# A change to a kernel

A Trainium2 kernel in Tile for eight cores. Each change is traced through the code before it is run; then its result is given, and at the end why.

## The inputs

From the reference program:

~~~python
kernel_name = 'mk_adj_ffn_d1_adj_r2_b4e8ac'
~~~

The reference program's inputs, by name, type and shape, before any split over the cores:

~~~text
x: bfloat16 [128, 64, 128]
adj: bfloat16 [128, 64, 64]
L0_gnn_W_rel: bfloat16 [128, 128]
L0_gnn_b_rel: bfloat16 [128]
L0_gnn_W_root: bfloat16 [128, 128]
L0_gnn_ln_gamma: bfloat16 [128]
L0_gnn_ln_beta: bfloat16 [128]
L0_ffn_Wg: bfloat16 [8, 128]
L0_ffn_bg: bfloat16 [8]
L0_ffn_W1: bfloat16 [8, 512, 128]
L0_ffn_b1: bfloat16 [8, 512]
L0_ffn_W2: bfloat16 [8, 128, 512]
L0_ffn_b2: bfloat16 [8, 128]
~~~

## The kernel

This version passes the check below.

~~~python
from contextlib import ExitStack
from concourse import bass, mybir
from concourse.masks import make_identity
FP32 = mybir.dt.float32
BF16 = mybir.dt.bfloat16
ALU = mybir.AluOpType
ACTF = mybir.ActivationFunctionType
AX = mybir.AxisListType
P = 128
NT = 8
G = 4
TPG = 2
GT = TPG * P
E = 8
HC = 4
EPS = 1e-5
def input_shard_spec():
    ax = ("core_a", "core_b", "hbm")
    return {
        "x": (ax, None, None),
        "adj": (ax, None, None),
        "L0_ffn_W1": (ax, None, None),
        "L0_ffn_W2": (ax, None, None),
        "L0_ffn_b1": (ax, None),
    }
def kernel(tc, ins, outs):
    nc = tc.nc
    with ExitStack() as ctx:
        ctx.enter_context(tc.manual_schedule())
        const = ctx.enter_context(tc.sbuf_pool(name="const", bufs=1))
        work = ctx.enter_context(tc.sbuf_pool(name="work", bufs=2))
        small = ctx.enter_context(tc.sbuf_pool(name="small", bufs=2))
        hpool = ctx.enter_context(tc.sbuf_pool(name="hpool", bufs=9))
        ps_up = ctx.enter_context(tc.psum_pool(name="ps_up", bufs=4))
        ps_acc = ctx.enter_context(tc.psum_pool(name="ps_acc", bufs=2))
        ps_m = ctx.enter_context(tc.psum_pool(name="ps_m", bufs=2))
        dram = ctx.enter_context(tc.tile_pool(name="dram", bufs=1, space=bass.MemoryType.DRAM))
        x_sb = const.tile([P, NT, P], BF16, name="x_sb")
        gb = const.tile([P, 2], BF16, name="gb")
        wcat = const.tile([P, 2, P], BF16, name="wcat")
        adj_sb = const.tile([P, NT, P], BF16, name="adj_sb")
        w1n = const.tile([P, HC, P], BF16, name="w1n")
        w2n = const.tile([P, P, HC], BF16, name="w2n")
        pad = const.tile([P, 4, P], BF16, name="pad")
        wg_sb = const.tile([E, P + 1], BF16, name="wg_sb")
        eps_t = const.tile([P, 2], FP32, name="eps_t")
        gbf = const.tile([P, 2], FP32, name="gbf")
        wgp = const.tile([P, 2, P], BF16, name="wgp")
        wgd = const.tile([E, P], FP32, name="wgd")
        wgT = const.tile([P, 2, E], BF16, name="wgT")
        ident = const.tile([P, P], BF16, name="ident")
        adjT = const.tile([P, NT, P], BF16, name="adjT")
        b1n = const.tile([P, HC], BF16, name="b1n")
        w1p = const.tile([P, HC, P], BF16, name="w1p")
        w1s = const.tile([P, HC * P], BF16, name="w1s")
        w2s = const.tile([P, HC * P], BF16, name="w2s")
        wT1 = const.tile([P, E, HC * P], BF16, name="wT1")
        wT2 = const.tile([P, E, HC * P], BF16, name="wT2")
        zt_bufs = [const.tile([P, 2 + 2 * (k == 2), P], BF16, name=f"zb{k}") for k in range(3)]
        cc_bufs = [const.tile([P, 2 + 2 * (k == 2), P], BF16, name=f"cb{k}") for k in range(3)]
        xv = ins["x"][:, :, :].flatten().rearrange("(t p d) -> p t d", p=P, d=P)
        av = ins["adj"][:, :, :].rearrange("(t b) i j -> b i t j", b=2)
        mine = const.tile([P, NT, P], BF16, name="mine")
        every = [const.tile([P, 8, 2 if g < 3 else 1, P], BF16, name=f"every{g}") for g in range(G + 1)]
        cc = ctx.enter_context(tc.collective(replica_groups=[list(range(8))],
                                             shared_outs=[ev[:] for ev in every] + [wT1[:], wT2[:]], sems=G + 3))
        zero = const.tile([P, 4, P], BF16, name="zero")
        nc.sync.dma_start(out=x_sb[:, 0:2, :], in_=xv[:, 0:2, :])
        nc.scalar.dma_start(out=w1n[:], in_=ins["L0_ffn_W1"][0].rearrange("(p c) d -> p c d", c=HC))
        make_identity(nc, ident[:])
        nc.gpsimd.dma_start(out=gb[:, 0:1], in_=ins["L0_gnn_ln_gamma"][:].unsqueeze(1))
        nc.gpsimd.dma_start(out=gb[:, 1:2], in_=ins["L0_gnn_ln_beta"][:].unsqueeze(1))
        nc.gpsimd.dma_start(out=wg_sb[:, 0:P], in_=ins["L0_ffn_Wg"][:, :])
        nc.gpsimd.dma_start(out=wg_sb[:, P:P + 1], in_=ins["L0_ffn_bg"][:].unsqueeze(1))
        nc.vector.memset(zero[:], 0.0)
        nc.vector.memset(pad[:], 0.0)
        nc.vector.memset(adj_sb[:], 0.0)
        nc.vector.memset(pad[0:1, 0, :], 1.0)
        nc.vector.memset(eps_t[:, 0:1], EPS)
        nc.vector.memset(eps_t[:, 1:2], EPS * EPS)
        nc.vector.memset(wgp[:], 0.0)
        for k in range(2):
            nc.vector.memset(zt_bufs[k][:], 1.0)
            nc.vector.memset(cc_bufs[k][:], 0.0)
        nc.scalar.dma_start(out=x_sb[:, 2:4, :], in_=xv[:, 2:4, :])
        nc.scalar.preload_act_table_set("natural_log_exp_and_others")
        nc.sync.dma_start(out=b1n[:], in_=ins["L0_ffn_b1"][0].rearrange("(p c) -> p c", c=HC))
        nc.sync.dma_start(out=w2n[:], in_=ins["L0_ffn_W2"][0].rearrange("d (p c) -> d p c", c=HC))
        nc.sync.dma_start(out=adj_sb[0:64, :, 0:64], in_=av[0])
        nc.sync.dma_start(out=adj_sb[64:128, :, 64:128], in_=av[1])
        nc.sync.dma_start(out=wcat[:, 0, :], in_=ins["L0_gnn_W_rel"][:, :])
        nc.sync.dma_start(out=wcat[:, 1, :], in_=ins["L0_gnn_W_root"][:, :])
        nc.sync.dma_start(out=pad[0:1, 1, :], in_=ins["L0_gnn_b_rel"][:].unsqueeze(0))
        nc.sync.dma_start(out=x_sb[:, 4:NT, :], in_=xv[:, 4:NT, :])
        nc.sync.dma_start(out=pad[0:E, 2, :], in_=ins["L0_ffn_b2"][:, :])
        nc.gpsimd.tensor_copy(gbf[:], gb[:])
        nc.gpsimd.tensor_tensor(out=w1p[:, :, 0:P - 1], in0=w1n[:, :, 0:P - 1],
                                in1=w1n[:, :, P - 1:P].to_broadcast([P, HC, P - 1]), op=ALU.subtract)
        nc.gpsimd.tensor_copy(w1p[:, :, P - 1:P], b1n[:].unsqueeze(2))
        def warm(n):
            w = ps_up.tile([P, 4, P], FP32, name="pup")
            for _ in range(n):
                nc.tensor.matmul(w[:], lhsT=zero[:, 0, :], rhs=zero[:], start=True, stop=True)
        warm(7)
        def prep_gate_a():
            nc.vector.tensor_scalar(out=wgd[:], in0=wg_sb[:, 0:P], scalar1=wg_sb[:, P - 1:P], scalar2=None,
                                    op0=ALU.subtract)
            nc.vector.tensor_copy(wgd[:, P - 1:P], wg_sb[:, P:P + 1])
            nc.vector.tensor_copy(wgp[0:E, 0, :], wgd[:])
            nc.vector.tensor_tensor(out=wgp[0:E, 1, :], in0=wgd[:], in1=wgp[0:E, 0, :], op=ALU.subtract)
        def prep_gate_b():
            pwg = ps_up.tile([P, 2, P], BF16, name="pup")
            nc.tensor.transpose(pwg[:, 0, :], wgp[:, 0, :], ident[:])
            nc.tensor.transpose(pwg[:, 1, :], wgp[:, 1, :], ident[:])
            nc.vector.tensor_copy(wgT[:], pwg[:, :, 0:E])
        def prep_adj(t0, n, eng):
            pa = ps_up.tile([P, n, P], BF16, name="pup")
            for k in range(n):
                nc.tensor.transpose(pa[:, k, :], adj_sb[:, t0 + k, :], ident[:])
            if eng:
                nc.scalar.copy(adjT[:, t0:t0 + n, :], pa[:])
            else:
                nc.vector.tensor_copy(adjT[:, t0:t0 + n, :], pa[:])
        load = {"a": 0.0, "v": 0.0}
        def ld(a=0.0, v=0.0):
            load["a"] += a
            load["v"] += v
        def evac_copy(dst, src, eng=None):
            if eng is None:
                eng = "a" if load["a"] + 0.48 <= load["v"] + 0.35 else "v"
            if eng == "a":
                ld(a=0.48)
                nc.scalar.copy(dst, src)
            else:
                ld(v=0.35)
                nc.vector.tensor_copy(dst, src)
        def prep_w2(eng):
            pw = ps_up.tile([P, HC, P], BF16, name="pup")
            for c in range(HC):
                nc.tensor.transpose(pw[:, c, :], w2n[:, :, c], ident[:])
            evac_copy(w2s[:], pw[:].rearrange("p c q -> p (c q)"), eng)
        def prep_w1(eng):
            pw = ps_up.tile([P, HC, P], BF16, name="pup")
            for c in range(HC):
                nc.tensor.transpose(pw[:, c, :], w1p[:, c, :], ident[:])
            evac_copy(w1s[:], pw[:].rearrange("p c q -> p (c q)"), eng)
        def ln_stats(src, n, tag):
            st = small.tile([P, n, 6], FP32, name="st" + tag)
            mv = small.tile([P, n, 2], FP32, name="mv" + tag)
            for t in range(n):
                nc.vector.bn_stats(out=st[:, t, :], in_=src[:, t, :])
            for t in range(n):
                nc.vector.bn_aggr(out=mv[:, t, :], in_=st[:, t, :])
            return mv
        def front(k, t0, n, res):
            sfx = str(n)
            psA, nmA = (ps_acc, "acc") if k == 1 else (ps_m, "pm")
            psB, nmB = (ps_up, "pup") if k == 1 else (ps_m, "pm")
            early = nc.vector if k == 0 else nc.gpsimd
            xg = x_sb[:, t0:t0 + n, :]
            mv = ln_stats(xg, n, "a" + sfx)
            ld(v=0.28 * n)
            yield
            if k == 2:
                yield
            ld(a=0.7)
            lnv = small.tile([P, 2, n], FP32, name="lnv" + sfx)
            rr = small.tile([P, 2, n], FP32, name="rr" + sfx)
            nc.scalar.activation(lnv[:, 1, :], mv[:, :, 1], ACTF.Ln, bias=eps_t[:, 1:2], scale=1.0 + EPS)
            nc.scalar.activation(rr[:, 1, :], lnv[:, 1, :], ACTF.Exp, scale=-0.5)
            nc.scalar.activation(lnv[:, 0, :], mv[:, :, 1], ACTF.Ln, bias=eps_t[:, 0:1], scale=1.0)
            nc.scalar.activation(rr[:, 0, :], lnv[:, 0, :], ACTF.Exp, scale=-0.5)
            yield
            hn = work.tile([P, n, P], BF16, name="hn" + sfx)
            for t in range(n):
                nc.vector.tensor_scalar(out=hn[:, t, :], in0=xg[:, t, :], scalar1=mv[:, t, 0:1],
                                        scalar2=rr[:, 1, t:t + 1], op0=ALU.subtract, op1=ALU.mult)
            if k == 2:
                ld(v=0.9)
                yield
            yield
            pt = psA.tile([P, n, P], BF16, name=nmA)
            for t in range(n):
                nc.tensor.transpose(pt[:, t, :], hn[:, t, :], ident[:])
            yield
            ld(a=0.2 + 0.11 * n)
            hT = work.tile([P, n, P], BF16, name="hT" + sfx)
            if k == 0:
                nc.vector.tensor_scalar(out=hT[:], in0=pt[:], scalar1=gbf[:, 0:1], scalar2=gbf[:, 1:2], op0=ALU.mult, op1=ALU.add)
            else:
                nc.scalar.activation(hT[:], pt[:], ACTF.Identity, bias=gbf[:, 1:2], scale=gbf[:, 0:1])
            yield
            ab = small.tile([P, 3, n], FP32, name="ab" + sfx)
            early.tensor_scalar(out=ab[:, 0, :], in0=rr[:, 0, :], scalar1=1.0, scalar2=1.0, op0=ALU.mult, op1=ALU.add)
            if k == 0:
                nc.vector.scalar_tensor_tensor(out=ab[:, 2, :], in0=rr[:, 0, :], scalar=-1.0, in1=mv[:, :, 0], op0=ALU.mult, op1=ALU.mult)
            else:
                nc.gpsimd.tensor_tensor(out=ab[:, 1, :], in0=rr[:, 0, :], in1=mv[:, :, 0], op=ALU.mult)
                nc.gpsimd.tensor_scalar(out=ab[:, 2, :], in0=ab[:, 1, :], scalar1=-1.0, scalar2=0.0, op0=ALU.mult, op1=ALU.add)
            s = work.tile([P, n, P], FP32, name="s" + sfx)
            for t in range(n):
                early.tensor_scalar(out=s[:, t, :], in0=xg[:, t, :], scalar1=ab[:, 0, t:t + 1],
                                    scalar2=ab[:, 2, t:t + 1], op0=ALU.mult, op1=ALU.add)
            yield
            pu = psA.tile([P, n, P], FP32, name=nmA)
            for t in range(n):
                nc.tensor.matmul(pu[:, t, :], lhsT=hT[:, t, :], rhs=wcat[:, 0, :], start=(t == 0), stop=(t == n - 1))
            pc = psA.tile([P, n, P], FP32, name=nmA)
            for t in range(n):
                nc.tensor.matmul(pc[:, t, :], lhsT=hT[:, t, :], rhs=wcat[:, 1, :], start=(t == 0), stop=False)
            for t in range(n):
                nc.tensor.matmul(pc[:, t, :], lhsT=pad[:, 0, :], rhs=pad[:, 1, :], start=False, stop=False)
            yield
            ld(a=0.05 + 0.11 * n)
            u = work.tile([P, n, P], BF16, name="u" + sfx)
            nc.scalar.copy(u[:], pu[:])
            yield
            for t in range(n):
                nc.tensor.matmul(pc[:, t, :], lhsT=adjT[:, t0 + t, :], rhs=u[:, t, :], start=False, stop=(t == n - 1))
            yield
            y = work.tile([P, n, P], FP32, name="y" + sfx, bufs=2)
            nc.vector.scalar_tensor_tensor(out=y[:], in0=pc[:], scalar=0.0, in1=s[:], op0=ALU.max, op1=ALU.add)
            mv2 = ln_stats(y, n, "b" + sfx)
            ld(v=0.43 * n)
            yield
            if k == 2:
                yield
            ld(a=0.3)
            ln2 = small.tile([P, n], FP32, name="ln2" + sfx)
            nc.scalar.activation(ln2[:], mv2[:, :, 1], ACTF.Ln, bias=eps_t[:, 0:1], scale=1.0)
            r2 = small.tile([P, n], FP32, name="r2" + sfx)
            nc.scalar.activation(r2[:], ln2[:], ACTF.Exp, scale=-0.5)
            yield
            z = zt_bufs[k]
            for t in range(n):
                nc.vector.tensor_scalar(out=z[:, t, 0:P - 1], in0=y[:, t, 0:P - 1], scalar1=mv2[:, t, 0:1],
                                        scalar2=r2[:, t:t + 1], op0=ALU.subtract, op1=ALU.mult)
            ld(v=0.26 * n)
            if k == 2:
                yield
            yield
            pz = psB.tile([P, n, P], BF16, name=nmB)
            for t in range(n):
                nc.tensor.transpose(pz[:, t, :], z[:, t, :], ident[:])
            yield
            ld(a=0.05 + 0.11 * n)
            zT = work.tile([P, n * P], BF16, name="zT" + sfx)
            nc.scalar.copy(zT[:], pz[:].rearrange("p t q -> p (t q)"))
            for j in range(n // 2):
                res[j]["zT"] = zT[:, j * GT:(j + 1) * GT]
                res[j]["y"] = y[:, 2 * j:2 * j + 2, :]
            yield
            pg = psB.tile([P, n, E], FP32, name=nmB)
            for t in range(n):
                for j in range(2):
                    nc.tensor.matmul(pg[:, t, :], lhsT=zT[:, t * P:(t + 1) * P], rhs=wgT[:, j, :],
                                     start=(t == 0 and j == 0), stop=(t == n - 1 and j == 1))
            yield
            ld(v=0.35)
            mx = small.tile([P, n, 8], FP32, name="mx" + sfx)
            for t in range(n):
                nc.vector.max(out=mx[:, t, :], in_=pg[:, t, :])
            dd = small.tile([P, n, E], FP32, name="dd" + sfx)
            nc.vector.tensor_tensor(out=dd[:], in0=pg[:], in1=mx[:, :, 0:1].to_broadcast([P, n, E]), op=ALU.subtract)
            mk = small.tile([P, n, E], FP32, name="mk" + sfx)
            nc.vector.tensor_tensor(out=mk[:], in0=pg[:], in1=mx[:, :, 1:2].to_broadcast([P, n, E]), op=ALU.is_ge)
            yield
            ex = small.tile([P, n, E], FP32, name="ex" + sfx)
            nc.scalar.activation(ex[:], dd[:], ACTF.Exp)
            yield
            ld(v=0.4)
            em = small.tile([P, n, E], FP32, name="em" + sfx)
            nc.vector.tensor_tensor(out=em[:], in0=ex[:], in1=mk[:], op=ALU.mult)
            sm = small.tile([P, n], FP32, name="sm" + sfx)
            nc.vector.reduce_sum(out=sm[:], in_=em[:], axis=AX.X)
            rs = small.tile([P, n], FP32, name="rs" + sfx)
            nc.vector.reciprocal(rs[:], sm[:])
            c = cc_bufs[k]
            if k == 0:
                c32 = small.tile([P, n, E], FP32, name="c32" + sfx)
                nc.vector.tensor_tensor(out=c32[:], in0=em[:], in1=rs[:].unsqueeze(2).to_broadcast([P, n, E]), op=ALU.mult)
                nc.vector.tensor_copy(c[:, :, 0:E], c32[:])
                res[0]["c"] = c32
            else:
                nc.vector.tensor_tensor(out=c[:, :, 0:E], in0=em[:], in1=rs[:].unsqueeze(2).to_broadcast([P, n, E]), op=ALU.mult)
            yield
            pct = ps_up.tile([P, n, P], BF16, name="pup")
            for t in range(n):
                nc.tensor.transpose(pct[:, t, :], c[:, t, :], ident[:])
            yield
            ld(v=0.2)
            cT = work.tile([P, n * P], BF16, name="cT" + sfx)
            nc.vector.tensor_copy(cT[:], pct[:].rearrange("p t q -> p (t q)"))
            for j in range(n // 2):
                res[j]["cT"] = cT[:, j * GT:(j + 1) * GT]
            yield
            if k > 0:
                cd = dram.tile([E, n * P], BF16, name=f"cd{k}")
                nc.sync.dma_start(out=cd[:], in_=cT[0:E, :])
                for j in range(n // 2):
                    cbc = work.tile([P, E, GT], BF16, name="cbc", bufs=3)
                    for q in range(2):
                        nc.sync.dma_start(out=cbc[:, 4 * q:4 * q + 4, :],
                                          in_=cd[4 * q:4 * q + 4, j * GT:(j + 1) * GT].partition_broadcast(P))
                    res[j]["cbc"] = cbc
                yield
        def scale_z(g, k):
            r = res[g]
            load["v"] += 0.34
            if k == 0:
                r["zc"] = work.tile([P, E, GT], BF16, name="zc")
            nc.vector.tensor_tensor(out=r["zc"][:, 2 * k:2 * k + 2, :], in0=r["zT"].unsqueeze(1).to_broadcast([P, 2, GT]),
                                    in1=r["cbc"][:, 2 * k:2 * k + 2, :], op=ALU.mult)
        def relu_evac(dst, src):
            if load["a"] + 0.48 <= load["v"] + 0.6:
                ld(a=0.48)
                nc.scalar.activation(dst, src, ACTF.Relu)
            else:
                ld(v=0.6)
                nc.vector.tensor_scalar(out=dst, in0=src, scalar1=0.0, scalar2=None, op0=ALU.max)
        def up(e, rhs):
            h = hpool.tile([P, HC, GT], BF16, name="h")
            for j in range(2):
                pu = ps_up.tile([P, 2, GT], FP32, name="pup")
                for c in range(2):
                    nc.tensor.matmul(pu[:, c, :], lhsT=wT1[:, e, (2 * j + c) * P:(2 * j + c + 1) * P], rhs=rhs, start=(c == 0), stop=(c == 1))
                relu_evac(h[:, 2 * j:2 * j + 2, :], pu[:])
            return h
        def up1(e, rhs):
            h = hpool.tile([P, HC, P], BF16, name="h1")
            pu = ps_up.tile([P, HC, P], FP32, name="pup")
            for c in range(HC):
                nc.tensor.matmul(pu[:, c, :], lhsT=wT1[:, e, c * P:(c + 1) * P], rhs=rhs, start=(c == 0), stop=(c == HC - 1))
            relu_evac(h[:], pu[:])
            return h
        def ffn0(r):
            hs = {}
            accs = work.tile([P, TPG, P], FP32, name="accs", bufs=1)
            def down(e):
                pd = ps_acc.tile([P, TPG, P], FP32, name="acc")
                for c in range(HC):
                    for t in range(TPG):
                        nc.tensor.matmul(pd[:, t, :], lhsT=hs[e][:, c, t * P:(t + 1) * P], rhs=wT2[:, e, c * P:(c + 1) * P],
                                         start=(c == 0 and t == 0), stop=(c == HC - 1 and t == TPG - 1))
                prev = r["y"] if e == 0 else accs
                load["v"] += 0.55
                for t in range(TPG):
                    nc.vector.scalar_tensor_tensor(out=accs[:, t, :], in0=pd[:, t, :], scalar=r["c"][:, t, e:e + 1],
                                                   in1=prev[:, t, :], op0=ALU.mult, op1=ALU.add)
            for e in range(E):
                hs[e] = up(e, r["zT"])
                yield
                if e >= 2:
                    down(e - 2)
                    yield
            down(E - 2)
            yield
            down(E - 1)
            pb = ps_acc.tile([P, TPG, P], FP32, name="acc")
            for t in range(TPG):
                nc.tensor.matmul(pb[:, t, :], lhsT=r["cT"][:, t * P:(t + 1) * P], rhs=pad[:, 2, :], start=(t == 0), stop=(t == TPG - 1))
            nc.vector.tensor_tensor(out=mine[:, 0:TPG, :], in0=pb[:], in1=accs[:], op=ALU.add)
            yield
        def ffn(t0, n, r, j0):
            accs = ps_acc.tile([P, n, P], FP32, name="acc")
            zc = r["zc"]
            hs = {}
            def down(e):
                for c in range(HC):
                    for t in range(n):
                        nc.tensor.matmul(accs[:, t, :], lhsT=hs[e][:, c, t * P:(t + 1) * P], rhs=wT2[:, e, c * P:(c + 1) * P],
                                         start=False, stop=(e == E - 1 and c == HC - 1 and t == n - 1))
            lag = 2 if n == 2 else 3
            for e in range(E):
                rhs = zc[:, e, j0 * P:(j0 + n) * P]
                hs[e] = up(e, rhs) if n == 2 else up1(e, rhs)
                if e == 1:
                    for t in range(n):
                        nc.tensor.matmul(accs[:, t, :], lhsT=r["cT"][:, (j0 + t) * P:(j0 + t + 1) * P], rhs=pad[:, 2, :],
                                         start=(t == 0), stop=False)
                yield
                if e >= lag:
                    down(e - lag)
                    yield
            for e in range(E - lag, E):
                down(e)
                yield
            nc.vector.tensor_tensor(out=mine[:, t0:t0 + n, :], in0=accs[:], in1=r["y"][:, j0:j0 + n, :], op=ALU.add)
            ld(v=0.1 + 0.13 * n)
            yield
        def step(gen, n=1):
            for _ in range(n):
                if next(gen, "end") == "end":
                    return False
            return True
        res = [{} for _ in range(G)]
        f = [front(0, 0, 2, res[0:1]), front(1, 2, 2, res[1:2]), front(2, 4, 4, res[2:4])]
        V, PL = nc.vector, nc.gpsimd
        step(f[0], 2)
        step(f[1], 2)
        step(f[0], 2)
        prep_w1("a")
        winc = [0, 0]
        winc[0] = cc.remote_dma_broadcast_einops(wT1[:], w1s[:], remote_sem=cc.sems[G + 1], repeat="R p f -> S p R f")
        prep_adj(0, 2, 1)
        step(f[1], 2)
        step(f[0], 1)
        step(f[0], 2)
        step(f[0], 1)
        prep_w2("a")
        winc[1] = cc.remote_dma_broadcast_einops(wT2[:], w2s[:], remote_sem=cc.sems[G + 2], repeat="R p f -> S p R f")
        step(f[1], 2)
        nc.gpsimd.memset(zt_bufs[2][:], 1.0)
        nc.gpsimd.memset(cc_bufs[2][:], 0.0)
        step(f[0], 1)
        prep_adj(2, 2, 1)
        step(f[1], 2)
        warm(2)
        step(f[0], 1)
        step(f[1], 1)
        warm(3)
        step(f[0], 1)
        prep_gate_a()
        step(f[0], 2)
        prep_gate_b()
        step(f[0], 1)
        step(f[1], 1)
        warm(1)
        step(f[0], 2)
        step(f[1], 1)
        cc.wait_inc(cc.sems[G + 1], winc[0], acquire=[wT1[:]])
        cc.wait_inc(cc.sems[G + 2], winc[1], acquire=[wT2[:]])
        load["a"] = load["v"] = 0.0
        ov = outs[0][:, :, :].flatten().rearrange("(r t p d) -> p r t d", r=8, t=NT, p=P)
        chunks = [(0, 2), (2, 2), (4, 2), (6, 1), (7, 1)]
        inc = {}
        def send(j):
            t0, n = chunks[j]
            inc[j] = cc.remote_dma_broadcast_einops(every[j][:], mine[:, t0:t0 + n, :],
                                                    remote_sem=cc.sems[j], repeat="R p t d -> S p R t d")
        def store(j):
            t0, n = chunks[j]
            cc.wait_inc(cc.sems[j], inc[j], acquire=[every[j][:]])
            for t in range(n):
                nc.sync.dma_start(out=ov[:, :, t0 + t, :], in_=every[j][:, :, t, :])
        k = 0
        fg = ffn0(res[0])
        while step(fg):
            if k < 2:
                step(f[0])
            step(f[1])
            if k >= 1:
                step(f[2])
            if k == 3:
                prep_adj(4, 4, 1)
                ld(a=0.48)
            if k == 5:
                step(f[0], 2)
            k += 1
        step(f[1], 100)
        scale_z(1, 0)
        scale_z(1, 1)
        for i, (t0, n) in enumerate(chunks[1:], 1):
            g = min(i, 3)
            fg = ffn(t0, n, res[g], i - g)
            k = 0
            while step(fg):
                step(f[2])
                if i < 4 and k in (0, 3):
                    scale_z(g, 2 + k // 3)
                if i < 3 and k in (10, 12):
                    scale_z(i + 1, (k - 10) // 2)
                if k == 2:
                    send(i - 1)
                if k == 10:
                    store(i - 1)
                k += 1
        send(G)
        store(G)
~~~

## The check

Each version is built for the chip and then run in the instruction-level simulator with its race detector on. The run must end, and the outputs must be finite and agree with the reference within bounds. A version can fail by a data race, a semaphore race, a deadlock, NaN or inf, wrong values, a read of memory that it has not written, or a refusal by the build. The simulator fills memory that was never written with NaN and refuses most reads of bytes that still belong to an earlier tile. Tile gives a tile its slot at its first write; tiles of one tag take their slots in the order in which the code first writes them, while other ready work may be reordered; a deadlock over slots is found when the kernel is built.

## Change 1, to the kernel above

~~~diff
--- before.py
+++ after.py
@@ -50,6 +50,7 @@
         wgT = const.tile([P, 2, E], BF16, name="wgT")
         ident = const.tile([P, P], BF16, name="ident")
         adjT = const.tile([P, NT, P], BF16, name="adjT")
+        sel = const.tile([P, E, P], BF16, name="sel")
         b1n = const.tile([P, HC], BF16, name="b1n")
         w1p = const.tile([P, HC, P], BF16, name="w1p")
         w1s = const.tile([P, HC * P], BF16, name="w1s")
@@ -78,6 +79,8 @@
         nc.vector.memset(pad[0:1, 0, :], 1.0)
         nc.vector.memset(eps_t[:, 0:1], EPS)
         nc.vector.memset(eps_t[:, 1:2], EPS * EPS)
+        mhalf = const.tile([P, 4], FP32, name="mhalf")
+        nc.vector.memset(mhalf[:], -0.5)
         nc.vector.memset(wgp[:], 0.0)
         for k in range(2):
             nc.vector.memset(zt_bufs[k][:], 1.0)
@@ -94,20 +97,21 @@
         nc.sync.dma_start(out=x_sb[:, 4:NT, :], in_=xv[:, 4:NT, :])
         nc.sync.dma_start(out=pad[0:E, 2, :], in_=ins["L0_ffn_b2"][:, :])
         nc.gpsimd.tensor_copy(gbf[:], gb[:])
-        nc.gpsimd.tensor_tensor(out=w1p[:, :, 0:P - 1], in0=w1n[:, :, 0:P - 1],
-                                in1=w1n[:, :, P - 1:P].to_broadcast([P, HC, P - 1]), op=ALU.subtract)
-        nc.gpsimd.tensor_copy(w1p[:, :, P - 1:P], b1n[:].unsqueeze(2))
+        def prep_sub():
+            nc.vector.tensor_tensor(out=w1p[:, :, 0:P - 1], in0=w1n[:, :, 0:P - 1],
+                                    in1=w1n[:, :, P - 1:P].to_broadcast([P, HC, P - 1]), op=ALU.subtract)
+            nc.vector.tensor_copy(w1p[:, :, P - 1:P], b1n[:].unsqueeze(2))
         def warm(n):
             w = ps_up.tile([P, 4, P], FP32, name="pup")
             for _ in range(n):
                 nc.tensor.matmul(w[:], lhsT=zero[:, 0, :], rhs=zero[:], start=True, stop=True)
         warm(7)
         def prep_gate_a():
-            nc.vector.tensor_scalar(out=wgd[:], in0=wg_sb[:, 0:P], scalar1=wg_sb[:, P - 1:P], scalar2=None,
+            nc.gpsimd.tensor_scalar(out=wgd[:], in0=wg_sb[:, 0:P], scalar1=wg_sb[:, P - 1:P], scalar2=None,
                                     op0=ALU.subtract)
-            nc.vector.tensor_copy(wgd[:, P - 1:P], wg_sb[:, P:P + 1])
-            nc.vector.tensor_copy(wgp[0:E, 0, :], wgd[:])
-            nc.vector.tensor_tensor(out=wgp[0:E, 1, :], in0=wgd[:], in1=wgp[0:E, 0, :], op=ALU.subtract)
+            nc.gpsimd.tensor_copy(wgd[:, P - 1:P], wg_sb[:, P:P + 1])
+            nc.gpsimd.tensor_copy(wgp[0:E, 0, :], wgd[:])
+            nc.gpsimd.tensor_tensor(out=wgp[0:E, 1, :], in0=wgd[:], in1=wgp[0:E, 0, :], op=ALU.subtract)
         def prep_gate_b():
             pwg = ps_up.tile([P, 2, P], BF16, name="pup")
             nc.tensor.transpose(pwg[:, 0, :], wgp[:, 0, :], ident[:])
@@ -152,6 +156,7 @@
             for t in range(n):
                 nc.vector.bn_aggr(out=mv[:, t, :], in_=st[:, t, :])
             return mv
+        slack = [False]
         def front(k, t0, n, res):
             sfx = str(n)
             psA, nmA = (ps_acc, "acc") if k == 1 else (ps_m, "pm")
@@ -163,13 +168,13 @@
             yield
             if k == 2:
                 yield
-            ld(a=0.7)
+            ld(a=0.3)
             lnv = small.tile([P, 2, n], FP32, name="lnv" + sfx)
             rr = small.tile([P, 2, n], FP32, name="rr" + sfx)
             nc.scalar.activation(lnv[:, 1, :], mv[:, :, 1], ACTF.Ln, bias=eps_t[:, 1:2], scale=1.0 + EPS)
             nc.scalar.activation(rr[:, 1, :], lnv[:, 1, :], ACTF.Exp, scale=-0.5)
-            nc.scalar.activation(lnv[:, 0, :], mv[:, :, 1], ACTF.Ln, bias=eps_t[:, 0:1], scale=1.0)
-            nc.scalar.activation(rr[:, 0, :], lnv[:, 0, :], ACTF.Exp, scale=-0.5)
+            nc.gpsimd.tensor_scalar(out=lnv[:, 0, :], in0=mv[:, :, 1], scalar1=EPS, scalar2=0.0, op0=ALU.add, op1=ALU.add)
+            nc.gpsimd.tensor_tensor(out=rr[:, 0, :], in0=lnv[:, 0, :], in1=mhalf[:, 0:n], op=ALU.pow)
             yield
             hn = work.tile([P, n, P], BF16, name="hn" + sfx)
             for t in range(n):
@@ -179,6 +184,8 @@
                 ld(v=0.9)
                 yield
             yield
+            if slack[0]:
+                yield
             pt = psA.tile([P, n, P], BF16, name=nmA)
             for t in range(n):
                 nc.tensor.transpose(pt[:, t, :], hn[:, t, :], ident[:])
@@ -202,6 +209,8 @@
                 early.tensor_scalar(out=s[:, t, :], in0=xg[:, t, :], scalar1=ab[:, 0, t:t + 1],
                                     scalar2=ab[:, 2, t:t + 1], op0=ALU.mult, op1=ALU.add)
             yield
+            if slack[0]:
+                yield
             pu = psA.tile([P, n, P], FP32, name=nmA)
             for t in range(n):
                 nc.tensor.matmul(pu[:, t, :], lhsT=hT[:, t, :], rhs=wcat[:, 0, :], start=(t == 0), stop=(t == n - 1))
@@ -219,11 +228,16 @@
                 nc.tensor.matmul(pc[:, t, :], lhsT=adjT[:, t0 + t, :], rhs=u[:, t, :], start=False, stop=(t == n - 1))
             yield
             y = work.tile([P, n, P], FP32, name="y" + sfx, bufs=2)
-            nc.vector.scalar_tensor_tensor(out=y[:], in0=pc[:], scalar=0.0, in1=s[:], op0=ALU.max, op1=ALU.add)
-            mv2 = ln_stats(y, n, "b" + sfx)
-            ld(v=0.43 * n)
-            yield
-            if k == 2:
+            st2 = small.tile([P, n, 6], FP32, name="stb" + sfx)
+            mv2 = small.tile([P, n, 2], FP32, name="mvb" + sfx)
+            for t in range(0, n, 2):
+                nc.vector.scalar_tensor_tensor(out=y[:, t:t + 2, :], in0=pc[:, t:t + 2, :], scalar=0.0, in1=s[:, t:t + 2, :],
+                                               op0=ALU.max, op1=ALU.add)
+                for j in range(t, t + 2):
+                    nc.vector.bn_stats(out=st2[:, j, :], in_=y[:, j, :])
+                for j in range(t, t + 2):
+                    nc.vector.bn_aggr(out=mv2[:, j, :], in_=st2[:, j, :])
+                ld(v=0.9)
                 yield
             ld(a=0.3)
             ln2 = small.tile([P, n], FP32, name="ln2" + sfx)
@@ -239,6 +253,8 @@
             if k == 2:
                 yield
             yield
+            if slack[0]:
+                yield
             pz = psB.tile([P, n, P], BF16, name=nmB)
             for t in range(n):
                 nc.tensor.transpose(pz[:, t, :], z[:, t, :], ident[:])
@@ -250,6 +266,8 @@
                 res[j]["zT"] = zT[:, j * GT:(j + 1) * GT]
                 res[j]["y"] = y[:, 2 * j:2 * j + 2, :]
             yield
+            if slack[0]:
+                yield
             pg = psB.tile([P, n, E], FP32, name=nmB)
             for t in range(n):
                 for j in range(2):
@@ -284,6 +302,8 @@
             else:
                 nc.vector.tensor_tensor(out=c[:, :, 0:E], in0=em[:], in1=rs[:].unsqueeze(2).to_broadcast([P, n, E]), op=ALU.mult)
             yield
+            if slack[0]:
+                yield
             pct = ps_up.tile([P, n, P], BF16, name="pup")
             for t in range(n):
                 nc.tensor.transpose(pct[:, t, :], c[:, t, :], ident[:])
@@ -299,18 +319,26 @@
                 nc.sync.dma_start(out=cd[:], in_=cT[0:E, :])
                 for j in range(n // 2):
                     cbc = work.tile([P, E, GT], BF16, name="cbc", bufs=3)
-                    for q in range(2):
+                    for q in range(k == 1, 2):
                         nc.sync.dma_start(out=cbc[:, 4 * q:4 * q + 4, :],
                                           in_=cd[4 * q:4 * q + 4, j * GT:(j + 1) * GT].partition_broadcast(P))
                     res[j]["cbc"] = cbc
                 yield
-        def scale_z(g, k):
+        def scale_z(g, q):
             r = res[g]
-            load["v"] += 0.34
-            if k == 0:
+            if "zc" not in r:
                 r["zc"] = work.tile([P, E, GT], BF16, name="zc")
-            nc.vector.tensor_tensor(out=r["zc"][:, 2 * k:2 * k + 2, :], in0=r["zT"].unsqueeze(1).to_broadcast([P, 2, GT]),
-                                    in1=r["cbc"][:, 2 * k:2 * k + 2, :], op=ALU.mult)
+            if g == 0 or (g == 1 and q < 2):
+                ld(v=0.6)
+                pb = ps_up.tile([P, 2, GT], FP32, name="pup")
+                for j in range(2):
+                    nc.tensor.matmul(pb[:, j, :], lhsT=sel[:, 2 * q + j, :], rhs=r["cT"], start=(j == 0), stop=(j == 1))
+                by = pb[:]
+            else:
+                ld(v=0.34)
+                by = r["cbc"][:, 2 * q:2 * q + 2, :]
+            nc.vector.tensor_tensor(out=r["zc"][:, 2 * q:2 * q + 2, :], in0=r["zT"].unsqueeze(1).to_broadcast([P, 2, GT]),
+                                    in1=by, op=ALU.mult)
         def relu_evac(dst, src):
             if load["a"] + 0.48 <= load["v"] + 0.6:
                 ld(a=0.48)
@@ -335,20 +363,30 @@
             return h
         def ffn0(r):
             hs = {}
+            S = 4
             accs = work.tile([P, TPG, P], FP32, name="accs", bufs=1)
+            acc = []
             def down(e):
-                pd = ps_acc.tile([P, TPG, P], FP32, name="acc")
+                if e < S:
+                    dst = ps_acc.tile([P, TPG, P], FP32, name="acc")
+                else:
+                    dst = acc[0]
                 for c in range(HC):
                     for t in range(TPG):
-                        nc.tensor.matmul(pd[:, t, :], lhsT=hs[e][:, c, t * P:(t + 1) * P], rhs=wT2[:, e, c * P:(c + 1) * P],
-                                         start=(c == 0 and t == 0), stop=(c == HC - 1 and t == TPG - 1))
-                prev = r["y"] if e == 0 else accs
-                load["v"] += 0.55
-                for t in range(TPG):
-                    nc.vector.scalar_tensor_tensor(out=accs[:, t, :], in0=pd[:, t, :], scalar=r["c"][:, t, e:e + 1],
-                                                   in1=prev[:, t, :], op0=ALU.mult, op1=ALU.add)
+                        nc.tensor.matmul(dst[:, t, :], lhsT=hs[e][:, c, t * P:(t + 1) * P], rhs=wT2[:, e, c * P:(c + 1) * P],
+                                         start=(e < S and c == 0 and t == 0), stop=((e < S or e == E - 1) and c == HC - 1 and t == TPG - 1))
+                if e < S:
+                    ld(v=0.55)
+                    prev = r["y"] if e == 0 else accs
+                    for t in range(TPG):
+                        nc.vector.scalar_tensor_tensor(out=accs[:, t, :], in0=dst[:, t, :], scalar=r["c"][:, t, e:e + 1],
+                                                       in1=prev[:, t, :], op0=ALU.mult, op1=ALU.add)
             for e in range(E):
-                hs[e] = up(e, r["zT"])
+                if e == S:
+                    acc.append(ps_acc.tile([P, TPG, P], FP32, name="acc"))
+                    for t in range(TPG):
+                        nc.tensor.matmul(acc[0][:, t, :], lhsT=r["cT"][:, t * P:(t + 1) * P], rhs=pad[:, 2, :], start=(t == 0), stop=False)
+                hs[e] = up(e, r["zT"] if e < S else r["zc"][:, e, :])
                 yield
                 if e >= 2:
                     down(e - 2)
@@ -356,10 +394,7 @@
             down(E - 2)
             yield
             down(E - 1)
-            pb = ps_acc.tile([P, TPG, P], FP32, name="acc")
-            for t in range(TPG):
-                nc.tensor.matmul(pb[:, t, :], lhsT=r["cT"][:, t * P:(t + 1) * P], rhs=pad[:, 2, :], start=(t == 0), stop=(t == TPG - 1))
-            nc.vector.tensor_tensor(out=mine[:, 0:TPG, :], in0=pb[:], in1=accs[:], op=ALU.add)
+            nc.vector.tensor_tensor(out=mine[:, 0:TPG, :], in0=acc[0][:], in1=accs[:], op=ALU.add)
             yield
         def ffn(t0, n, r, j0):
             accs = ps_acc.tile([P, n, P], FP32, name="acc")
@@ -396,40 +431,42 @@
         res = [{} for _ in range(G)]
         f = [front(0, 0, 2, res[0:1]), front(1, 2, 2, res[1:2]), front(2, 4, 4, res[2:4])]
         V, PL = nc.vector, nc.gpsimd
+        def bcast_w(j, dst, src):
+            return cc.remote_dma_broadcast_einops(dst[:], src[:], remote_sem=cc.sems[G + 1 + j], repeat="R p f -> S p R f")
         step(f[0], 2)
+        prep_sub()
+        prep_w1("a")
         step(f[1], 2)
         step(f[0], 2)
-        prep_w1("a")
-        winc = [0, 0]
-        winc[0] = cc.remote_dma_broadcast_einops(wT1[:], w1s[:], remote_sem=cc.sems[G + 1], repeat="R p f -> S p R f")
+        prep_gate_a()
+        w1inc = bcast_w(0, wT1, w1s)
         prep_adj(0, 2, 1)
+        step(f[0], 1)
         step(f[1], 2)
-        step(f[0], 1)
         step(f[0], 2)
         step(f[0], 1)
         prep_w2("a")
-        winc[1] = cc.remote_dma_broadcast_einops(wT2[:], w2s[:], remote_sem=cc.sems[G + 2], repeat="R p f -> S p R f")
+        w2inc = bcast_w(1, wT2, w2s)
+        step(f[0], 1)
         step(f[1], 2)
         nc.gpsimd.memset(zt_bufs[2][:], 1.0)
         nc.gpsimd.memset(cc_bufs[2][:], 0.0)
+        nc.gpsimd.memset(sel[:], 0.0)
+        nc.gpsimd.tensor_copy(sel[0:E, :, :], ident[0:E, 0:E].unsqueeze(2).to_broadcast([E, E, P]))
+        prep_gate_b()
         step(f[0], 1)
         prep_adj(2, 2, 1)
         step(f[1], 2)
-        warm(2)
         step(f[0], 1)
         step(f[1], 1)
-        warm(3)
-        step(f[0], 1)
-        prep_gate_a()
+        warm(4)
         step(f[0], 2)
-        prep_gate_b()
         step(f[0], 1)
         step(f[1], 1)
-        warm(1)
         step(f[0], 2)
         step(f[1], 1)
-        cc.wait_inc(cc.sems[G + 1], winc[0], acquire=[wT1[:]])
-        cc.wait_inc(cc.sems[G + 2], winc[1], acquire=[wT2[:]])
+        cc.wait_inc(cc.sems[G + 1], w1inc, acquire=[wT1[:]])
+        cc.wait_inc(cc.sems[G + 2], w2inc, acquire=[wT2[:]])
         load["a"] = load["v"] = 0.0
         ov = outs[0][:, :, :].flatten().rearrange("(r t p d) -> p r t d", r=8, t=NT, p=P)
         chunks = [(0, 2), (2, 2), (4, 2), (6, 1), (7, 1)]
@@ -445,31 +482,36 @@
                 nc.sync.dma_start(out=ov[:, :, t0 + t, :], in_=every[j][:, :, t, :])
         k = 0
         fg = ffn0(res[0])
+        step(f[0], 1)
         while step(fg):
-            if k < 2:
-                step(f[0])
+            if k == 0:
+                step(f[0], 1)
+            if k == 2:
+                step(f[0], 3)
+            if k in (3, 5):
+                scale_z(0, 2 + (k - 3) // 2)
             step(f[1])
-            if k >= 1:
-                step(f[2])
+            if k == 1:
+                slack[0] = True
             if k == 3:
                 prep_adj(4, 4, 1)
                 ld(a=0.48)
-            if k == 5:
-                step(f[0], 2)
+            if k >= 1:
+                step(f[2])
+            if k in (14, 15):
+                scale_z(1, k - 14)
             k += 1
         step(f[1], 100)
-        scale_z(1, 0)
-        scale_z(1, 1)
         for i, (t0, n) in enumerate(chunks[1:], 1):
             g = min(i, 3)
             fg = ffn(t0, n, res[g], i - g)
             k = 0
             while step(fg):
-                step(f[2])
+                step(f[2], 2)
                 if i < 4 and k in (0, 3):
                     scale_z(g, 2 + k // 3)
-                if i < 3 and k in (10, 12):
-                    scale_z(i + 1, (k - 10) // 2)
+                if i < 3 and k in (14, 15):
+                    scale_z(i + 1, k - 14)
                 if k == 2:
                     send(i - 1)
                 if k == 10:
~~~

### Trace

1. Hunks in order.
- `sel` [128, 8, 128] BF16 and `mhalf` [128, 4] FP32 join `const`, about 2 KiB per partition.
- The w1p subtract moves from GpSimd at the top into `prep_sub` on Vector. `prep_gate_a` moves from Vector to GpSimd.
- `front`: `rr[:, 0, :]` becomes add plus pow on GpSimd; `slack[0]` adds yields; y and its statistics are cut into pairs; `cbc` for k == 1 loads only q = 1.
- `scale_z`: for g 0 and g 1 with q < 2 the broadcast comes from a matmul into a `pup` tile.
- `ffn0`: experts 4 to 7 accumulate in one long-lived `acc` tile.
- Driver: reordered steps, `bcast_w`, one fewer warm tile per region, new trip numbers.

2. Constants. `mhalf` is filled whole by `nc.vector.memset(mhalf[:], -0.5)`; the use is `mhalf[:, 0:n]`, n at most 4. `sel` is zeroed on all 128 partitions, then `sel[0:E, :, :]` takes `ident[0:E, 0:E].unsqueeze(2)` broadcast, so sel[p, e, m] = 1 only where p = e. Both are written before any `scale_z`.

3. w1p. Are its bytes written before the transposes? `prep_sub()` stands directly before `prep_w1("a")`, and w1n and b1n are loaded above. The 127 columns and the last column fill the tile. The broadcasts keep `cc.sems[G + 1 + j]` = sems 5 and 6, and the waits use `w1inc` and `w2inc` on the same two. Closed.

4. Gate preparation. wgp is memset on Vector before GpSimd writes rows 0 to 7, and Tile orders the two. Operands are SBUF only, as GpSimd needs. `scalar1=wg_sb[:, P - 1:P]` is a BF16 pointer scalar; the Trainium skill grants own-dtype scalars to the Vector engine and does not say for GpSimd. This remains a small doubt.

5. `rr[:, 0, :]`. Old value exp(-0.5 ln(var + EPS)); new value (var + EPS)^-0.5, the same number. lnv rows 0 and 1 are written by different engines at disjoint bytes. Whether GpSimd takes `ALU.pow` in tensor_tensor is not stated by the Trainium skill; another small doubt.

6. f[0] count. Segments for k = 0: 1 stats, 2 rr, 3 hn, 4 pt, 5 hT, 6 s, 7 pu/pc, 8 u, 9 adjacency, 10 y, 11 r2, 12 z, 13 pz, 14 zT, 15 pg, 16 max, 17 ex, 18 c, 19 pct, 20 cT. Driver steps before the waits: 2+2+1+2+1+1+1+1+2+1+2 = 16. adjT 0 and 1 are prepared after segment 4, before 9. `prep_gate_b` runs after segment 9, before 15. The extra `step(f[0], 1)` before the loop is 17; k = 0 gives 18, so `res[0]["c"]` exists. At k = 2, slack is already True (set at k = 1), so the three steps are the slack yield, pct and cT. cT exists by the end of k = 2.

7. Does `ffn0` read anything too soon? Its yields: up0 k0, up1 k1, up2 k2, down0 k3, up3 k4, down1 k5, up4 k6. down0 needs c from k = 0. `scale_z(0, 2)` at k = 3 writes zc 4:6 and `scale_z(0, 3)` at k = 5 writes 6:8. The bias matmul and up4 at k = 6 find cT and zc[:, 4]. Experts 0 to 3 never read zc, so its unwritten half is never touched.

8. f[1] count. Before the loop: 2+2+2+2+1+1+1 = 11, with adjT 2 and 3 prepared before segment 9. Its pt, pu and pc use tag `acc`, last read in segment 10, so they are over before `ffn0`. In the loop: z k0, pz k1 (slack is set after this step), zT k2, slack k3, pg k4, max k5, ex k6, c k7, slack k8, pct k9, cT k10, cbc k11. `ffn0` yields 8 + 6 + 1 + 1 = 16 times, k 0 to 15, so `scale_z(1, 0)` at 14 and `scale_z(1, 1)` at 15 both run, after cT.

9. Half-loaded `cbc`. For k == 1 `range(k == 1, 2)` gives q = 1 alone, rows 4 to 7. g = 1 reads `cbc` only for q 2 and 3, rows 4:6 and 6:8. Every byte read was written.

10. f[2] count. It is stepped at k 1 to 15: 15 steps, through stats, two rr steps, hn and the empty yields, pt (7), s (9), slack, pu/pc (11), adjacency (13), y pairs (14, 15). adjT 4 to 7 comes at k = 3, adjacency at k = 13. In `ffn` i = 1, two steps per trip: r2, z, ..., pz at k 2, pg at k 3, c at k 5, cT at k 6, cbc at k 7. `scale_z(2, 0)` at k = 14 has its data. `ffn` yields 17 times for n = 2, so k = 14 and 15 run. For i = 3, up4 falls at k = 5, after `scale_z(3, 3)` at k = 3.

11. zc slots. Tag `zc` has two slots and four tiles. g2 is first written at i = 1, k = 14, when g0's reads in `ffn0` are all past; g3 at i = 2 when g1's are. No ring.

12. `acc` slots, two banks: pd0, pd1, acc[0], pd2, pd3. acc[0] takes pd0's bank after its evacuation; pd2 takes pd1's. pd3 is first written while acc[0] lives until the final add, and that add needs accs from down(3). Would pd3 insist on acc[0]'s bank? That would be a cycle. Slots come from a free pool at first write, so pd3 takes the bank pd2 releases after its two Vector ops. No cycle on that rule.

13. Accumulation in acc[0]. The bias matmul at t = 0 has start, which by the Trainium skill's PSUM page clears bits over the whole 2 KiB bank; t = 1 lands on clear bits and overwrites. down(4) to down(7) all run with start False and add. pd2 and pd3 start in another bank. In `scale_z` the two 256-column FP32 matmuls fill one bank of 2 KiB in the same way, and the multiply has one PSUM input only, as that page requires.

14. Values. sel row e times cT gives cT[e, n] on every partition; rows 8 to 127 of cT are finite zeros because cc_bufs was memset. Weights c are nonnegative, so relu of c·z through W1, the ones column included, equals c·relu. Residual y enters at e = 0, b2 through the bias matmul, and each expert once.

15. y in pairs: t = 0 and t = 2 cover four tiles; the yield between leaves pc alive, and pz comes later in tag `pm`. r2 follows both pairs.

16. Weighing. No certain fault was met. The riskiest new access is the long-held acc[0] beside pd3, closed by `if e < S: dst = ps_acc.tile(...)` taking the freed second bank; GpSimd pow and the BF16 scalar leave some chance of a build refusal. The forecast is a pass.

Verdict before the run: it passes the check (chance of passing: 82 in 100).

### Result

The version passed the check.

## Why change 1 passed

A near version deadlocked:

~~~text
concourse.bass_interp.DeadlockException: Deadlock detected!
Tile acc_592 (needed by I-593, InstMatmult from kernel.py::219) is waiting for a slot of tag 'acc' (without tag= or offset=, a tile's tag is its name) of pool 'ps_acc' (bufs=2); all of that tag's slots are held by acc_493, acc_587.
If the tiles on a line above must be live at the same time, raise bufs= for their tag or give some of them another tag.
Core 0, ins I-594, InstMatmult from kernel.py::219 deadlocked waiting for instruction I-593, InstMatmult from kernel.py::219 to start in instruction I-594
[cut]
~~~

From that version to this one:

~~~diff
--- before.py
+++ after.py
@@ -160,6 +160,6 @@
         def front(k, t0, n, res):
             sfx = str(n)
-            psA, nmA = (ps_acc, "acc") if k >= 1 else (ps_m, "pm")
-            psB, nmB = (ps_m, "pm")
+            psA, nmA = (ps_acc, "acc") if k == 1 else (ps_m, "pm")
+            psB, nmB = (ps_up, "pup") if k == 1 else (ps_m, "pm")
             early = nc.vector if k == 0 else nc.gpsimd
             xg = x_sb[:, t0:t0 + n, :]
@@ -369,5 +369,5 @@
             def down(e):
                 if e < S:
-                    dst = ps_m.tile([P, TPG, P], FP32, name="pm")
+                    dst = ps_acc.tile([P, TPG, P], FP32, name="acc")
                 else:
                     dst = acc[0]
~~~

The easiest place to break is tag `acc`, with two slots. `acc[0]` is first written at trip k = 6 of `ffn0` and held to the final add, so one slot is left. The line that keeps this right is `psA, nmA = (ps_acc, "acc") if k == 1 else (ps_m, "pm")`. It puts front 2's `pu` and `pc`, both issued at k = 11, in `pm`. There `pt` has been read, so two slots are free. Front 1's `acc` tiles are finished before `ffn0`, and `pd2` and `pd3` take turns in the second slot.

In the near version `k >= 1` sent front 2 to `acc`. The ids fit: from acc_587 to acc_592 is one tile and four matmuls, so n = 4, with acc_587 `pu` and acc_592 `pc`; acc_493 is `acc[0]`: the only other `acc` tile first written since then, front 2's `pt`, was read at k = 8. `pc` waits for `pu`'s slot, which the copy to `u` frees at k = 12. That copy is issued after expert 7's `up`, whose matmuls stand behind `pc` on TensorE; its first `relu_evac` stands ahead of the copy on ScalarE, since the load account gives 7.93 + 0.48 against 8.09 + 0.6. The ring closes.

The rule, from the message: a tile waits while every slot of its tag is held. Queue order supplies the rest.

The trace in hindsight. The forecast was right. Step 12 decided it: it follows `acc[0]` beside `pd3` and finds no ring. It is incomplete, since no step asks which tag front 2's `pu` and `pc` use at k = 11, though step 10 places them there; the second bank is free only because they are in `pm`.

Step 1 is false: "one fewer warm tile per region". The code drops `warm(2)`, `warm(3)` and `warm(1)` for one `warm(4)`, two fewer tiles in all.

The result settles steps 4 and 5: the build took the BF16 pointer scalar on GpSimd and `ALU.pow` there. The simulator pass shows nothing of either on a chip (not run).

To carry over. When a change makes one PSUM accumulator live across a whole phase, list every other tile of its tag first written in that phase. Where two of them must be live together, check whether the read that frees the first is queued behind work that waits on the second.
